# A change to a kernel

A Trainium2 kernel in raw Bass for eight cores. Each change is traced through the code before it is run; then its result is given, and at the end why.

## The inputs

The reference program's inputs, by name, type and shape, before any split over the cores:

~~~text
x: float32 [2, 2048, 512]
ctx_1024: float32 [2, 77, 512]
mask_SxS_ik1: int32 [2048, 2048]
mask_BxS2_ik0: int32 [2, 77]
L0_xattn_q_w: float32 [512, 512]
L0_xattn_q_b: float32 [512]
L0_xattn_k_w: float32 [512, 512]
L0_xattn_k_b: float32 [512]
L0_xattn_v_w: float32 [512, 512]
L0_xattn_v_b: float32 [512]
L0_xattn_o_w: float32 [512, 512]
L0_xattn_o_b: float32 [512]
L0_xattn_cq_w: float32 [512, 512]
L0_xattn_cq_b: float32 [512]
L0_xattn_ck_w: float32 [512, 512]
L0_xattn_ck_b: float32 [512]
L0_xattn_cv_w: float32 [512, 512]
L0_xattn_cv_b: float32 [512]
L0_xattn_co_w: float32 [512, 512]
L0_xattn_co_b: float32 [512]
L0_xattn_lin1_w: float32 [512, 2048]
L0_xattn_lin1_b: float32 [2048]
L0_xattn_lin2_w: float32 [2048, 512]
L0_xattn_lin2_b: float32 [512]
L0_xattn_ln1_g: float32 [512]
L0_xattn_ln1_b: float32 [512]
L0_xattn_ln2_g: float32 [512]
L0_xattn_ln2_b: float32 [512]
L0_xattn_ln3_g: float32 [512]
L0_xattn_ln3_b: float32 [512]
L1_xattn_Wq: float32 [512, 1024]
L1_xattn_bq: float32 [1024]
L1_xattn_Wk: float32 [512, 1024]
L1_xattn_bk: float32 [1024]
L1_xattn_Wv: float32 [512, 1024]
L1_xattn_bv: float32 [1024]
L1_xattn_Wo: float32 [1024, 512]
L1_xattn_bo: float32 [512]
L1_xattn_gamma: float32 [512]
L1_xattn_beta: float32 [512]
~~~

## The kernel

This version passes the check below. Parts that the changes do not touch are left out, as marked.

~~~python
from contextlib import ExitStack
import concourse.bass as bass
from concourse import mybir
F32 = mybir.dt.float32
F32R = mybir.dt.float32r
BF16 = mybir.dt.bfloat16
I32 = mybir.dt.int32
ALU = mybir.AluOpType
ACT = mybir.ActivationFunctionType
AX = mybir.AxisListType
CORES = 8
P = 128
# ... lines 13 to 15 left out
T = SHARE // P
# ... lines 17 to 28 left out
EPS = 1e-5
# ... lines 30 to 46 left out
        self.at, self.fills, self.turn, self.last = {}, [0] * 8, 0, [None] * 8
# ... lines 48 to 83 left out
class Ring:
# ... lines 85 to 88 left out
    def add(self, name, src, is_split, done, pieces=None):
# ... lines 90 to 112 left out
    def load(self, sp, name):
        u = self.index[name]
        if u >= 2:
            _, s, done, _ = self.units[u - 2]
# ... lines 117 to 122 left out
    def round(self, eng, name, parts=range(KC), copy=False):
        u = self.index[name]
        s = self.units[u][1]
        if 0 in parts and s >= 2:
            eng.wait_ge(*[x for x in self.units if x[1] == s - 2][0][2])
        for c in parts:
# ... lines 129 to 134 left out
    def rest(self, eng, name, parts=range(KC)):
        u = self.index[name]
        s = self.units[u][1]
        for c in parts:
# ... lines 139 to 154 left out
class Core:
    def __init__(self, nc, ctx, a, out):
# ... lines 157 to 160 left out
        self.banks = Banks(psum, self.sem("bank_ready"), [self.sem(f"bank{b}_read") for b in range(8)])
    def sem(self, name):
        return self.ctx.enter_context(self.nc.semaphore(name))
    def keep(self, name, shape, dt=F32):
        size = 2 if dt == BF16 else 4
        for n in shape[1:]:
            size *= n
        t = self.nc.alloc_sbuf_tensor_at(name, shape, dt, offset=self.top)
        self.top += -(-size // 32) * 32
        return t
    def at(self, name, kb, shape, dt=F32):
# ... lines 172 to 197 left out
        pair = EARLY + s // 3 * 2 + s % 3
# ... lines 199 to 209 left out
            if r == 10:
                yield "spread", j - 1
        if r == 11:
            yield "weigh", (j, 0)
            yield "weigh", (j, 1)
        if s == SLOTS - 4:
            yield "verdict", 0
    yield "sum", (JH - 1, 0)
    yield "sum", (JH - 1, 1)
    yield "sum", (JH - 1, 2)
    yield "weigh", (JH - 1, 2)
    yield "turn", JH - 1
    yield "join", (0, 0, 2)
    yield "spread", JH - 1
    yield "join", (0, 2, 3)
    yield "join", (1, 0, 3)
def cross_order(blocks, amid, ahead=0):
    pieces = 2 * blocks
    turn, weigh, product, total, norm, flip, flipped = LAGS
    late = ((("flipped", 0), flipped + pieces), *((("weigh", b), weigh + 2 * b) for b in range(blocks)),
            *((("out", p), product + p) for p in range(pieces)), (("sum", 0), total + pieces),
            (("norm", 0), norm + pieces), (("flip", 0), flip + pieces))
    for i in range(-ahead, 4 * T + flipped - 3 + pieces):
        if i + ahead < 4 * T:
            yield "score", i + ahead
        if 0 <= i - turn < 4 * T:
            yield "turn", i - turn
        yield from amid.get(i, ())
        for (what, part), lag in late:
            if i >= lag and (i - lag) % 4 == 0 and (i - lag) // 4 < T:
                yield what, ((i - lag) // 4, part)
class Setup:
# ... lines 242 to 261 stand in the diff
            pe.matmul(self.k.banks.psum[:, 7, 0:P], self.ident[:, :], self.ident[:, :], start=True, stop=True)
    def sync(self, sp):
        sp.dma_start(self.columns[:, :], self.k.a["columns"]).then_inc(self.columns_in, 16)
        sp.dma_start(self.context[:, :, :].rearrange("p c n -> p (c n)"), self.k.a["context_t"]).then_inc(
            self.context_in, 16)
COLUMN, COLUMNS = {}, 0
for _name, _n in (("q", 4), ("k", 4), ("cq", 4), ("ck", 4), ("lin1", 16), ("q1", 8), ("k1", 8)):
    COLUMN[_name] = COLUMNS
    COLUMNS += _n
class Choice:
    def __init__(self, k, setup):
        self.k, self.setup = k, setup
        self.mask = [k.at(f"mask{b}", kb, [P, T, KEYS], I32) for b, kb in enumerate((132, 140, 120, 120))]
        self.first = k.at("first_row", 128, [P, WIN], I32)
        self.differs = k.at("mask_differs", 16, [P, T, WIN])
        self.row, self.bias = k.at("window_row", 78, [1, WIN], I32), k.at("window_bias", 80, [1, WIN])
        self.least, self.bad = k.keep("least_mask", [P, NB + 2]), k.keep("bad", [P, 2])
        self.other = k.keep("fits_other", [1, 2], I32)
        self.mask_in = [k.sem(f"mask{b}_in") for b in range(NB)]
        self.row_in, self.first_in = k.sem("window_row_in"), k.sem("first_row_in")
        self.bias_made = k.sem("window_bias_made")
        self.seen, self.step = k.sem("mask_seen"), k.sem("choice_step")
    def sync_row(self, sp):
        sp.dma_start(self.row[:, :], self.k.a["mask_first"].unsqueeze(0)).then_inc(self.row_in, 16)
    def sync_first(self, sp):
        sp.dma_start(self.first[:, :], self.k.a["mask_first"].partition_broadcast(P)).then_inc(self.first_in, 16)
    def sync_mask(self, sp, b):
        sp.dma_start(self.mask[b][:, :, :].rearrange("p t n -> p (t n)"),
                     self.k.a["mask_blocks"][b * P:(b + 1) * P, :]).then_inc(self.mask_in[b], 16)
    def vector_bias(self, dve):
        dve.wait_ge(self.row_in, 16)
        dve.tensor_scalar(self.bias[:, :], self.row[:, :], 0.0, -BIG, ALU.not_equal, ALU.mult).then_inc(
            self.bias_made, 1)
# ... lines 295 to 309 left out
    def vector_decide(self, dve):
# ... lines 311 to 313 left out
        dve.scalar_tensor_tensor(self.bad[:, 1:2], self.bad[:, 0:1], 0.0, self.least[:, NB:NB + 1], ALU.is_equal,
                                 ALU.add).then_inc(self.step, 1)
        dve.wait_ge(self.step, 2)
        dve.scalar_tensor_tensor(self.bad[:, 0:1], self.least[:, NB + 1:NB + 2], 0.0, self.bad[:, 1:2],
                                 ALU.not_equal, ALU.add).then_inc(self.step, 1)
    def tensor(self, pe):
        banks = self.k.banks
        out = banks.claim(pe, "verdict")
        pe.wait_ge(self.setup.made, Setup.MADE)
# ... lines 323 to 337 left out
class Projections:
    def __init__(self, k, setup, choice):
        self.k, self.setup, self.choice = k, setup, choice
# ... lines 341 to 349 left out
        self.x_in = [k.sem(f"own_x{c}_in") for c in range(KC)]
        self.wx_in = k.sem("window_x_in")
        self.x_hi, self.x_split = k.sem("own_x_hi"), k.sem("own_x_split")
        self.wx_hi, self.wx_split = k.sem("window_x_hi"), k.sem("window_x_split")
        self.q_hi, self.k_hi = k.sem("q_hi"), k.sem("k_hi")
        self.v_row_in = k.sem("v_row_in")
        self.rows_one = k.sem("stack_rows_one")
        self.stacks_in = [k.sem(f"stacks{j}_in") for j in range(JH)]
# ... lines 358 to 369 left out
    def stack(self, sp, name, dst, parts, j):
        for part, h in enumerate(parts):
# ... lines 372 to 439 left out
    def vector_chunk(self, dve, name, hi_done, o):
# ... lines 441 to 444 left out
        dve.scalar_tensor_tensor(self.nat[name][1][:, o, :], k.banks.bank(f"{name}{o}")[:, 0:width],
                                 self.setup.columns[:, col:col + 1], self.nat[name][0][:, o, :].bitcast(F32),
                                 ALU.add, ALU.subtract).then_inc(k.banks.read_of(f"{name}{o}"), 1)
# ... lines 448 to 459 left out
    def vector_v(self, dve, t):
# ... lines 461 to 463 left out
        dve.tensor_tensor(self.v[:, t, :], k.banks.bank(f"v{t}"), self.v_row[:, :], ALU.add).then_inc(
            k.banks.read_of(f"v{t}"), 1)
class Context:
    def __init__(self, k, setup, name, heads, hd, k_units, v_units, kb, row_kb, raw_kb):
        self.k, self.setup, self.name, self.hd = k, setup, name, hd
        self.raw = {unit: k.at(f"{unit}_raw", kb8, [P, KC, BANK]) for unit, kb8 in raw_kb.items()}
        self.raw_in = {unit: k.sem(f"{unit}_raw_in") for unit in self.raw}
# ... lines 471 to 473 left out
        self.keys = k.at(f"{name}_keys", kb, [P, self.ng, CTX]) if kb else k.keep(f"{name}_keys", [P, self.ng, CTX])
        self.v = (k.at(f"{name}_values", kb + 2.5, [CTX, self.w]) if kb
                  else k.keep(f"{name}_values", [CTX, self.w]))
        self.row = k.at(f"{name}_v_row", row_kb, [CTX, self.w])
        self.row_in = k.sem(f"{name}_v_row_in")
# ... lines 479 to 519 left out
    def vector_k(self, dve, units=None):
        banks = self.k.banks
        for u in units or range(len(self.k_units)):
# ... lines 523 to 525 left out
            dve.tensor_tensor(self.keys[:, u * KC:(u + 1) * KC, :],
                              banks.bank(name)[:, 0:KC * CTX].rearrange("p (o n) -> p o n", n=CTX),
                              self.setup.columns[:, col:col + KC].unsqueeze(2).to_broadcast([P, KC, CTX]),
                              ALU.add).then_inc(banks.read_of(name), 1)
    def vector_v(self, dve):
        banks = self.k.banks
        dve.wait_ge(self.row_in, 16)
        for u in range(len(self.v_units)):
            name = f"{self.name}_v{u}"
            dve.wait_ge(banks.ready, banks.made(name))
            dve.tensor_tensor(self.v[:, u * BANK:(u + 1) * BANK], banks.bank(name)[0:CTX, :],
                              self.row[:, u * BANK:(u + 1) * BANK], ALU.add).then_inc(banks.read_of(name), 1)
class Attention:
    SCALE = float(HD0) ** -0.5
    def __init__(self, k, setup, proj, choice, context):
        self.k, self.setup, self.proj, self.choice, self.context = k, setup, proj, choice, context
# ... lines 542 to 546 left out
        self.most = [k.keep(f"minus_most{j}", [P, KC * T]) for j in range(JH)]
        self.most_row = [k.at(f"most_row{s}", 118 + s / 2, [KC * T, P], F32R) for s in range(2)]
        self.one = k.keep("inverse_sums", [P, T, KC])
        self.rows_in = [k.sem(f"most_rows{j}_in") for j in range(JH)]
        self.added, self.weighed = k.sem("weights_added"), k.sem("weighed")
        self.repeated = k.sem("inverse_repeated")
        self.hi_done, self.split = k.sem("att_hi"), k.sem("att_split")
        self.out = proj.nat["q"]
        banks = k.banks
        for what, n in attention_order():
# ... lines 557 to 580 left out
    def tensor(self, pe, join):
        banks, proj, ident = self.k.banks, self.proj, self.setup.ident
        for what, n in attention_order():
# ... lines 584 to 601 left out
            elif what == "rows":
                out = banks.claim(pe, f"m{n}")
                pe.wait_ge(self.setup.made, Setup.MADE)
# ... lines 605 to 701 left out
    def scalar_hi(self, act, j):
# ... lines 703 to 710 left out
        for half in range(2):
            cols = slice(half * SHARE // 2, (half + 1) * SHARE // 2)
            act.wait_ge(banks.read_of(f"i{j}"), banks.drained(f"i{j}") + half)
# ... lines 714 to 728 left out
    def vector_divide(self, dve, j):
# ... lines 730 to 738 left out
        for half in range(2):
            cols = slice(half * SHARE // 2, (half + 1) * SHARE // 2)
            dve.tensor_tensor(self.quotient[:, cols], self.av[:, cols], banks.bank(f"i{j}")[:, cols],
                              ALU.mult).then_inc(banks.read_of(f"i{j}"), 1)
    def lo_last(self, dve):
        j = JH - 1
        for half in range(2):
            cols = slice(half * SHARE // 2, (half + 1) * SHARE // 2)
            dve.wait_ge(self.hi_done, j + 1 + half)
# ... lines 748 to 753 left out
    def gpsimd_add(self, pool, j, o):
# ... lines 755 to 758 left out
        pool.tensor_tensor(self.both[:, o, :], self.weights[0][:, o, :], self.weights[1][:, o, :],
                           ALU.add).then_inc(self.added, 1)
class AllKeys:
    SCALE = Attention.SCALE
    def __init__(self, k, setup, proj):
        self.k, self.setup, self.out = k, setup, proj.nat["q"]
# ... lines 765 to 772 left out
        self.banks = Banks(k.banks.psum, k.sem("all_ready"), [k.sem(f"all_bank{b}_read") for b in range(8)])
# ... lines 774 to 777 left out
        for n in range(len(self.units)):
            self.banks.plan([f"s{n}_{b}" for b in range(NB)] + [f"t{n}_{b}" for b in range(NB)] + [f"o{n}"])
        self.w_in, self.x_in, self.row_in, self.mask_in = (k.sem(f"all_{n}_in") for n in ("w", "x", "v_row", "mask"))
        self.biased, self.lowest, self.exped, self.inverted, self.normed, self.hi_done = (
            k.sem(f"all_{n}") for n in ("mask_bias_made", "lowest", "exp_done", "inverted", "normed", "hi_done"))
# ... lines 783 to 798 left out
    def tensor(self, pe):
# ... lines 800 to 813 left out
        for n, (qt, o, j) in enumerate(self.units):
            rows = slice(j * HD0, (j + 1) * HD0)
            for b in range(NB):
                pe.matmul(banks.claim(pe, f"s{n}_{b}"), self.q[rows, o, qt * P:(qt + 1) * P],
                          self.keys[rows, o, b * KEYS:(b + 1) * KEYS], start=True, stop=True).then_inc(
                              banks.ready, 1)
            for b in range(NB):
                out = banks.claim(pe, f"t{n}_{b}")
                pe.wait_ge(self.normed, n + 1)
# ... lines 823 to 827 left out
            for b in range(NB):
                pe.wait_ge(banks.read_of(f"t{n}_{b}"), banks.drained(f"t{n}_{b}"))
# ... lines 830 to 847 left out
    def vector(self, dve):
        banks = self.banks
        dve.wait_ge(self.row_in, 16)
        for n, (name, b) in enumerate(self.jobs):
            for i in range(4):
                src = banks.bank(f"p{n}{i}")
                dve.wait_ge(banks.ready, banks.made(f"p{n}{i}"))
                if name == "v":
                    ins = dve.tensor_tensor(self.v[:, b * KT + i, :], src, self.v_row[:, :], ALU.add)
                else:
                    dst = self.q[:, i, :] if name == "q" else self.keys[:, i, b * KEYS:(b + 1) * KEYS]
                    col = COLUMN[name] + i
                    ins = dve.tensor_scalar(dst, src, self.setup.columns[:, col:col + 1], None, ALU.add)
                ins.then_inc(banks.read_of(f"p{n}{i}"), 1)
        for n, (qt, o, j) in enumerate(self.units):
            if o == 0 and j == 0:
                dve.wait_ge(self.mask_in, 16 * (qt + 1))
                dve.tensor_scalar(self.bias[:, :], self.mask[:, :, :].rearrange("p b n -> p (b n)"), 0.0, -BIG,
                                  ALU.not_equal, ALU.mult).then_inc(self.biased, 1)
                dve.wait_ge(self.biased, qt + 1)
            for b in range(NB):
                dve.wait_ge(banks.ready, banks.made(f"s{n}_{b}"))
                cols = slice(b * KEYS, (b + 1) * KEYS)
                dve.tensor_tensor_reduce(self.weights[:, cols], banks.bank(f"s{n}_{b}"), self.bias[:, cols],
                                         -self.SCALE, 3.0e38, ALU.add, ALU.min, self.lows[:, b:b + 1]).then_inc(
                                             banks.read_of(f"s{n}_{b}"), 1)
            for b in range(NB):
                dve.wait_ge(banks.read_of(f"s{n}_{b}"), banks.drained(f"s{n}_{b}"))
            dve.tensor_reduce(self.low[:, :], self.lows[:, :], AX.X, ALU.min).then_inc(self.lowest, 1)
            dve.wait_ge(self.exped, n + 1)
            dve.reciprocal(self.inverse[:, :], self.sum[:, :]).then_inc(self.inverted, 1)
            dve.wait_ge(self.inverted, n + 1)
            dve.tensor_scalar(self.weights[:, :], self.weights[:, :], self.inverse[:, :], None, ALU.mult).then_inc(
                self.normed, 1)
            for b in range(NB):
                dve.wait_ge(banks.ready, banks.made(f"t{n}_{b}"))
                dve.tensor_copy(self.weights_t[:, b * KT:(b + 1) * KT, :], banks.bank(f"t{n}_{b}").rearrange(
                    "p (c q) -> p c q", q=P)).then_inc(banks.read_of(f"t{n}_{b}"), 1)
            rows, cols = slice(o * HD0, (o + 1) * HD0), slice(qt * P, (qt + 1) * P)
            dve.wait_ge(self.hi_done, n + 1)
            dve.tensor_tensor(self.out[1][rows, j, cols], banks.bank(f"o{n}")[rows, 0:P],
                              self.out[0][rows, j, cols].bitcast(F32), ALU.subtract).then_inc(
                                  banks.read_of(f"o{n}"), 1)
class Tail:
# ... lines 892 to 903 stand in the diff
    def xn(self, t):
# ... lines 905 to 911 stand in the diff
            sp.dma_start(row[:, :], self.k.a[f"{self.name}_{src}"].partition_broadcast(P)).then_inc(self.rows_in, 16)
    def pool_bias(self, pool, t, before=None):
        pool.wait_ge(self.rows_in, 48)
        if before:
            pool.wait_ge(self.k.banks.ready, self.k.banks.made(before.xn(t)))
        pool.tensor_tensor(self.x[:, t, :], self.x[:, t, :], self.rows[0][:, :], ALU.add).then_inc(self.biased, 1)
    def vector(self, dve, t):
        self.vector_sum(dve, t)
        self.vector_norm(dve, t)
    def vector_sum(self, dve, t):
        banks, x = self.k.banks, self.x[:, t, :]
        dve.wait_ge(self.biased, t + 1)
        dve.wait_ge(banks.ready, banks.made(self.y(t)))
        dve.tensor_tensor(x, banks.bank(self.y(t)), x, ALU.add).then_inc(banks.read_of(self.y(t)), 1)
        dve.wait_ge(banks.read_of(self.y(t)), banks.drained(self.y(t)))
        dve.bn_stats(self.stats[t][:, :], x).then_inc(self.stats_done, 1)
        dve.wait_ge(self.stats_done, t + 1)
        dve.bn_aggr(self.mean_var[t][:, :], self.stats[t][:, :]).then_inc(self.var_done, 1)
        dve.wait_ge(self.var_done, t + 1)
        dve.scalar_tensor_tensor(x, x, self.mean_var[t][:, 0:1], self.rows[1][:, :], ALU.subtract,
                                 ALU.mult).then_inc(self.gained, 1)
# ... lines 933 to 948 stand in the diff
        pe.wait_ge(self.normed, t + 1)
        for c in range(KC):
            last = pe.transpose(out[:, c * P:(c + 1) * P], self.x[:, t, c * P:(c + 1) * P], self.setup.ident[:, :])
        last.then_inc(banks.ready, 1)
    def scalar_turned(self, act, t):
        banks = self.k.banks
        act.wait_ge(banks.ready, banks.made(self.xn(t)))
        act.activation(self.xt[0][:, :, t * P:(t + 1) * P], banks.bank(self.xn(t)).rearrange("p (c q) -> p c q", q=P),
                       ACT.Copy).then_inc(self.hi_done, 1)
    def vector_turned(self, dve, t):
        banks = self.k.banks
        dve.wait_ge(self.hi_done, t + 1)
        dve.tensor_tensor(self.xt[1][:, :, t * P:(t + 1) * P], banks.bank(self.xn(t)).rearrange("p (c q) -> p c q", q=P),
                          self.xt[0][:, :, t * P:(t + 1) * P].bitcast(F32), ALU.subtract).then_inc(
                              banks.read_of(self.xn(t)), 1)
    def vector_all(self, dve):
        for what, t in (("norm", 0), ("norm", 1), ("turned", 0), ("norm", 2), ("turned", 1), ("norm", 3),
                        ("turned", 2), ("turned", 3)):
            if what == "norm":
                self.vector(dve, t)
            else:
                self.vector_turned(dve, t)
    def wait_turned(self, pe, tiles=range(T)):
        banks = self.k.banks
        for t in tiles:
            pe.wait_ge(banks.read_of(self.xn(t)), banks.drained(self.xn(t)))
# ... lines 975 to 981 stand in the diff
        name, w = self.tail.y(t), k.ring.of("o")
        out = k.banks.claim(pe, name) if 0 in chunks else k.banks.bank(name)
        for c in chunks:
            pe.wait_ge(self.att.split, c + 1)
            if t == 0:
                k.ring.wait_split(pe, "o", c)
            last = product(pe, out, [h[:, c, t * P:(t + 1) * P] for h in self.att.out],
                           [h[:, c, :] for h in w], c == 0, c == KC - 1)
        return last
# ... lines 991 to 997 stand in the diff
                begun = t < self.EARLY and not again
                self.part(pe, t, range(KC - 1 if begun else 0, KC)).then_inc(self.k.banks.ready, 1)
class Cross:
    def __init__(self, k, setup, name, heads, hd, context, before, tail, q_units, o_units, q_kb, at, kd_kb, sc_kb,
                 pt_kb, small_kb, mask_kb=None, amid=None, filler=None):
        self.k, self.setup, self.name, self.hd, self.context = k, setup, name, hd, context
        self.before, self.tail, self.q_units, self.o_units, self.masked = before, tail, q_units, o_units, mask_kb is not None
        self.ng, self.hg = heads * hd // P, P // hd
        self.gb = self.ng // 4
        self.filler = filler
        self.order = lambda ahead=0: cross_order(self.gb, amid, ahead)
        self.scale = float(hd) ** -0.5
        self.q = k.halves_at(f"{name}_q", q_kb, [P, self.ng, SHARE])
        self.att = at
        self.kd = k.halves_at(f"{name}_kd", kd_kb, [P, self.ng, self.hg * CTX])
        self.sc = [k.at(f"{name}_weights{s}", sc_kb + 4.9375 * s, [P, heads, CTX]) for s in range(2)]
        self.pt = [k.at(f"{name}_weights_t{s}", pt_kb + 8 * s, [CTX, heads, P]) for s in range(2)]
        self.top, self.neg, self.sums, self.inverse = (
            k.at(f"{name}_{n}", small_kb + i / 4, [P, T * heads])
            for i, n in enumerate(("max", "neg_max", "sums", "inverse")))
        self.zeroed, self.kd_hi, self.kd_split = (k.sem(f"{name}_kd_{n}") for n in ("zeroed", "hi", "split"))
        self.q_hi, self.maxed, self.negated, self.inverted, self.weighted, self.att_hi = (
            k.sem(f"{name}_{n}") for n in ("q_hi", "maxed", "negated", "inverted", "weighted", "att_hi"))
        if self.masked:
            self.one_row = k.at("one_row", mask_kb, [1, P], F32R)
            self.mask_i = k.at("context_mask", mask_kb + 0.5, [1, CTX], I32)
            self.mask_row = k.at("mask_row", mask_kb + 0.8125, [1, 4, CTX], F32R)
            self.mask_in, self.mask_made = k.sem("context_mask_in"), k.sem("mask_row_made")
    def plan(self):
        banks = self.k.banks
        for o in range(self.ng):
            if o == 2:
                banks.plan([self.before.xn(T - 1)])
            banks.plan([f"{self.name}_q{o}_0"])
        for what, n in self.order():
            if what == "score":
                banks.plan([f"{self.name}_s{n}"], (n % 3,))
            elif what == "turn":
                banks.plan([f"{self.name}_p{n}"], (3 + n % 2,))
            elif what == "query":
                banks.plan([f"{self.name}_q{n}_1"], (5 + n % 3,))
            elif what == "key":
                self.filler.plan_k((n,), (6 + n,))
            elif what == "weigh":
                banks.plan([f"{self.name}_o{n[0]}{n[1]}"], (5,))
            elif what == "out" and n[1] == 2 * self.gb - 1:
                banks.plan([self.tail.y(n[0])], (6 + n[0] % 2,))
            elif what == "flip" and self.filler:
                t = n[0]
                if t == T - 2:
                    self.filler.plan_v((0, 1), (3, 4))
                if t < T - 1:
                    banks.plan([self.tail.xn(t)], (t,))
    def gpsimd_zero(self, pool):
        for h in self.kd:
            pool.memset(h[:, :, :].bitcast(F32), 0.0).then_inc(self.zeroed, 1)
        if self.masked:
            pool.memset(self.one_row[:, :].bitcast(F32), 1.0).then_inc(self.zeroed, 1)
    def blocks(self, h):
        rows = slice(h * self.hd, (h + 1) * self.hd)
        return [d[rows, :, h * CTX:(h + 1) * CTX] for d in self.kd], self.context.keys[rows, :, :]
    def scalar_kd(self, act):
        banks = self.k.banks
        act.wait_ge(self.zeroed, 2)
        for u in range(len(self.context.k_units)):
            name = f"{self.context.name}_k{u}"
            act.wait_ge(banks.read_of(name), banks.drained(name))
# ... lines 1065 to 1073 stand in the diff
            pool.wait_ge(self.kd_split, h + 1)
    def vector_mask(self, dve):
        dve.wait_ge(self.mask_in, 16)
        for h in range(4):
            dve.tensor_scalar(self.mask_row[:, h, :], self.mask_i[:, :], 0.0, -BIG, ALU.is_equal,
                              ALU.mult).then_inc(self.mask_made, 1)
    def query(self, pe, o, half):
        k = self.k
        unit, oo = self.q_units[o // KC], o % KC
        w, cols = k.ring.of(unit), slice(half * SHARE // 2, (half + 1) * SHARE // 2)
        if o == 0:
            self.before.wait_turned(pe, range(half * T // 2, (half + 1) * T // 2))
        out = k.banks.claim(pe, f"{self.name}_q{o}_{half}")
        for c in range(KC):
            if oo == 0 and half == 0:
                k.ring.wait_split(pe, unit, c)
            last = product(pe, out[:, cols], [h[:, c, oo * P:(oo + 1) * P] for h in w],
                           [h[:, c, cols] for h in self.before.xt], c == 0, c == KC - 1)
        last.then_inc(k.banks.ready, 1)
    def tensor_q(self, pe):
        for o in range(self.ng):
            if o == 2:
                self.before.turn(pe, T - 1)
            self.query(pe, o, 0)
    def tensor(self, pe):
        k, banks, name = self.k, self.k.banks, self.name
        pe.wait_ge(self.kd_split, self.hg)
        if self.masked:
            pe.wait_ge(self.mask_made, 4)
            pe.wait_ge(self.zeroed, 3)
        for what, n in self.order():
            if what == "score":
                t, g = divmod(n, 4)
# ... lines 1107 to 1110 left out
                for m in range(self.gb):
                    o = g * self.gb + m
                    if t % 2 == 0:
                        q = f"{name}_q{o}_{t // 2}"
                        pe.wait_ge(banks.read_of(q), banks.drained(q))
                    cols = slice(m * self.hg * CTX, (m + 1) * self.hg * CTX)
# ... lines 1117 to 1131 left out
            elif what == "weigh":
# ... lines 1133 to 1140 left out
                for o in range(4):
                    for h in range(self.hg):
                        head = (b * 4 + o) * self.hg + h
# ... lines 1144 to 1147 left out
            elif what == "flip" and self.filler:
                if n[0] == T - 2:
                    self.filler.tensor_v(pe)
                if n[0] < T - 1:
                    self.tail.turn(pe, n[0])
            elif what == "out":
                t, piece = n
                out = banks.claim(pe, self.tail.y(t)) if piece == 0 else banks.bank(self.tail.y(t))
# ... lines 1156 to 1165 left out
    def scalar_q(self, act, o, half):
        banks, name = self.k.banks, f"{self.name}_q{o}_{half}"
        act.wait_ge(banks.ready, banks.made(name))
        col = COLUMN["cq" if self.name == "cross" else "q1"] + o
        cols = slice(half * SHARE // 2, (half + 1) * SHARE // 2)
        act.activation(self.q[0][:, o, cols], banks.bank(name)[:, cols], ACT.Identity,
                       bias=self.setup.columns[:, col:col + 1]).then_inc(self.q_hi, 1)
    def vector_q(self, dve, o, half):
        banks, name = self.k.banks, f"{self.name}_q{o}_{half}"
        dve.wait_ge(self.q_hi, half * self.ng + o + 1)
        col = COLUMN["cq" if self.name == "cross" else "q1"] + o
        cols = slice(half * SHARE // 2, (half + 1) * SHARE // 2)
        dve.scalar_tensor_tensor(self.q[1][:, o, cols], banks.bank(name)[:, cols], self.setup.columns[:, col:col + 1],
                                 self.q[0][:, o, cols].bitcast(F32), ALU.add, ALU.subtract).then_inc(
                                     banks.read_of(name), 1)
    def scalar(self, act):
        banks, name = self.k.banks, self.name
        for what, n in self.order(SCALAR_AHEAD):
# ... lines 1184 to 1208 left out
            elif what == "flip" and self.filler:
                if n[0] < T - 1:
                    self.tail.scalar_turned(act, n[0])
    def vector(self, dve, between):
# ... lines 1213 to 1216 left out
        for what, n in self.order(VECTOR_AHEAD):
# ... lines 1218 to 1248 left out
            elif what == "sum":
                self.tail.vector_sum(dve, n[0])
            elif what == "norm":
                self.tail.vector_norm(dve, n[0])
            elif what == "flipped" and self.filler and n[0] < T - 2:
                self.tail.vector_turned(dve, n[0])
            between(what, n)
    def gpsimd(self, pool, between):
# ... lines 1257 to 1263 left out
        for what, n in self.order():
# ... lines 1265 to 1269 left out
            elif what == "norm":
                self.tail.pool_rstd(pool, n[0])
            between(what, n)
class Feed:
    RING = 3
    def __init__(self, k, setup, before, tail):
        self.k, self.setup, self.before, self.tail = k, setup, before, tail
        self.h = k.halves_at("hidden", 62, [P, NF, SHARE])
        self.raw = k.at("hidden_raw", 126, [P, self.RING, SHARE])
        self.hi_done, self.split, self.used = k.sem("hidden_hi"), k.sem("hidden_split"), k.sem("lin2_used")
        k.banks.plan([before.xn(T - 1)], (2,))
        k.banks.plan([f"h{o}" for o in range(NF)], (5, 6, 7, 0, 1, 2, 3, 4) * 2)
        tail.plan_ends()
# ... lines 1283 to 1302 left out
    def tensor_down(self, pe):
        k = self.k
        for f in range(4):
            w = k.ring.of(f"lin2_{f}")
            for t in range(T):
                out = k.banks.claim(pe, self.tail.y(t)) if f == 0 else k.banks.bank(self.tail.y(t))
                for c in range(KC):
                    if t == 0:
                        k.ring.wait_split(pe, f"lin2_{f}", c)
                        pe.wait_ge(self.split, f * KC + c + 1)
                    last = product(pe, out, [h[:, f * KC + c, t * P:(t + 1) * P] for h in self.h],
                                   [h[:, c, :] for h in w], f == 0 and c == 0, f == 3 and c == KC - 1)
                if f == 3:
                    last.then_inc(k.banks.ready, 1)
                    if t > 0:
                        self.tail.turn(pe, t - 1)
            if f < 3:
                last.then_inc(self.used, 1)
    def scalar(self, act, f):
        banks = self.k.banks
        for o in range(f * KC, (f + 1) * KC):
            bias = self.setup.columns[:, COLUMN["lin1"] + o:COLUMN["lin1"] + o + 1]
            act.wait_ge(banks.ready, banks.made(f"h{o}"))
            act.activation(self.h[0][:, o, :], banks.bank(f"h{o}"), ACT.Relu, bias=bias).then_inc(self.hi_done, 1)
            if o >= self.RING:
                act.wait_ge(self.split, o - self.RING + 1)
            act.activation(self.raw[:, o % self.RING, :], banks.bank(f"h{o}"), ACT.Relu, bias=bias).then_inc(
                banks.read_of(f"h{o}"), 1)
    def gpsimd(self, pool, between):
        banks = self.k.banks
        for o in range(NF):
            between(o)
            pool.wait_ge(self.hi_done, o + 1)
            pool.wait_ge(banks.read_of(f"h{o}"), banks.drained(f"h{o}"))
            pool.tensor_tensor(self.h[1][:, o, :], self.raw[:, o % self.RING, :], self.h[0][:, o, :].bitcast(F32),
                               ALU.subtract).then_inc(self.split, 1)
def build(nc, a, out):
    with ExitStack() as ctx:
        k = Core(nc, ctx, a, out)
        ready = k.banks.ready
# ... lines 1343 to 1351 stand in the diff
        rows0, rows1 = ([k.at(f"rows{s}_{n}", kb + 2 * i, [P, D]) for i, n in enumerate(("bias", "gain", "shift"))]
                        for s, kb in enumerate((24, 37)))
        xt = k.halves_at("x_t", 46, [P, KC, SHARE])
        c0 = Context(k, setup, "c0", H0, HD0, ["ck"], ["cv"], 0, 150, {"ck": 132, "cv": 140})
        c1 = Context(k, setup, "c1", H1, HD1, ["k1_0", "k1_1"], ["v1_0", "v1_1"], 30, 0,
                     {"v1_0": 116, "v1_1": 124})
        banks = k.banks
        choice = Choice(k, setup)
        proj = Projections(k, setup, choice)
        att = Attention(k, setup, proj, choice, c0)
        everywhere = AllKeys(k, setup, proj)
        tail1 = Tail(k, setup, "ln1", k.stream, rows0, xt)
        join = Join(k, att, tail1)
        tail2 = Tail(k, setup, "ln2", k.stream, rows1, xt)
        cross = Cross(k, setup, "cross", H0, HD0, c0, tail1, tail2, ["cq"], ["co"], 62, att.out, 78, 88, 98, 114,
                      amid={1: (("key", 0),), 2: (("keyed", 0), ("key", 1)), 3: (("keyed", 1),),
                            **{4 + o: (("query", o),) for o in range(4)}}, filler=c1)
        cross.plan()
        tail3 = Tail(k, setup, "ln3", k.stream, rows0, xt)
        feed = Feed(k, setup, tail2, tail3)
        tail4 = Tail(k, setup, "ln4", k.stream, rows1, None)
        second = Cross(k, setup, "second", H1, HD1, c1, tail3, tail4, ["q1_0", "q1_1"], ["o1_0", "o1_1"], 62,
                       k.halves_at("second_att", 94, [P, 8, SHARE]), 132, 142, 0, 126, 43,
                       amid={o: (("query", o),) for o in range(8)})
        second.plan()
        assert k.top <= k.region, (k.top, k.region)
        def until(name):
            return ready, banks.made(name)
        last_tile = T - 1
        for name, split, done in (
                ("q", 1, until("q3")), ("k", 1, until("k3")), ("v", 1, until(f"v{WT - 1}")), ("o", 1, until(tail1.y(last_tile))), ("cq", 1, until("cross_q3_1")),
                ("k1_0", 0, until("c1_k0")), ("k1_1", 0, until("c1_k1")), ("co", 1, until(tail2.y(last_tile))),
                ("lin1_0", 1, until("h3")),
# ... lines 1385 to 1388 left out
            pieces = [k.sem(f"{name}_piece{c}_in") for c in range({"q": KC, "k": 2}[name])] if name in ("q", "k") else None
            k.ring.add(name, a["weights"][WEIGHT[name]], split, done, pieces)
        ring = k.ring
        stream_in = k.sem("stream_in")
        stored = k.sem("stored")
        def tensor_rest(pe, again):
            join.tensor(pe, again)
            cross.tensor_q(pe)
            cross.tensor(pe)
            feed.tensor_up(pe)
            feed.tensor_down(pe)
            second.tensor_q(pe)
            second.tensor(pe)
        def scalar_rest(act):
            cross.scalar_kd(act)
            for t in range(T):
                tail1.scalar_turned(act, t)
            for o in range(cross.ng):
                cross.scalar_q(act, o, 0)
            cross.scalar(act)
            tail2.scalar_turned(act, T - 1)
            ring.round(act, "lin1_1")
            for f in range(4):
                feed.scalar(act, f)
                if f == 2:
                    second.scalar_kd(act)
# ... lines 1415 to 1422 left out
            for o in range(second.ng):
                second.scalar_q(act, o, 0)
            second.scalar(act)
        def vector_rest(dve):
            tail1.vector_all(dve)
            for o in range(cross.ng):
                cross.vector_q(dve, o, 0)
# ... lines 1430 to 1434 left out
            cross.vector(dve, between)
# ... lines 1436 to 1438 left out
            second.vector_mask(dve)
# ... lines 1440 to 1442 left out
            for o in range(second.ng):
                second.vector_q(dve, o, 0)
# ... lines 1445 to 1447 left out
            second.vector(dve, between)
        with nc.Block() as block:
            @block.sync
            def _(sp):
# ... lines 1452 to 1489 left out
                tail1.sync_rows(sp)
# ... lines 1491 to 1507 left out
                sp.wait_ge(tail1.normed, T)
# ... lines 1509 to 1511 left out
                sp.dma_start(second.mask_i[:, :], a["context_mask"]).then_inc(second.mask_in, 16)
                for f in range(2, 4):
                    ring.load(sp, f"lin1_{f}")
                sp.wait_ge(tail2.normed, T)
# ... lines 1516 to 1520 left out
                for t in range(T):
                    sp.wait_ge(tail4.normed, t + 1)
# ... lines 1523 to 1525 left out
            def _(pe):
# ... lines 1527 to 1540 left out
            def _(act):
# ... lines 1542 to 1578 left out
            def _(dve):
# ... lines 1580 to 1612 left out
                        choice.vector_differs(dve)
                    if s in (36, 37, 40):
                        choice.vector_look(dve, (36, 37, 40).index(s))
                    if s == 41:
                        choice.vector_decide(dve)
                choice.vector_other(dve)
                att.vector_invert(dve, JH - 1)
                att.vector_divide(dve, JH - 1)
                att.lo_last(dve)
                with dve.If(choice.told(dve, 0)):
                    vector_rest(dve)
                with dve.Else():
                    dve.wait_ge(att.split, JH + 1)
                    everywhere.vector(dve)
                    everywhere.wait_done(dve)
                    vector_rest(dve)
            @block.gpsimd
            def _(pool):
                setup.gpsimd(pool)
                for j in range(JH):
                    proj.gpsimd_rows(pool, j)
                for j in range(JH - 1):
                    for o in range(KC):
                        att.gpsimd_add(pool, j, o)
                    if j > 0:
                        att.lo(pool, j - 1)
                ring.rest(pool, "o")
                ring.rest(pool, "cq")
                att.lo(pool, JH - 2)
                pool.wait_ge(stream_in, 16)
                for t in range(T):
                    tail1.pool_bias(pool, t)
                with pool.If(choice.told(pool, 1)):
# ... lines 1646 to 1654 stand in the diff
                    if what == "score" and n == 2:
                        tail2.pool_bias(pool, T - 1, tail1)
                    if what == "score" and 5 <= n < 9:
                        ring.rest(pool, "co", (n - 5,))
                    if what == "score" and n >= 10 and n % 2 == 0:
                        ring.rest(pool, "lin1_0", ((n - 10) // 2,))
                cross.gpsimd(pool, between)
                ring.rest(pool, "lin1_0", (KC - 1,))
                ring.rest(pool, "lin1_1")
                def between(o):
                    if 1 <= o < 1 + T:
                        tail3.pool_bias(pool, o - 1, tail2)
# ... lines 1667 to 1673 stand in the diff
                ring.rest(pool, "q1_1")
                for t in range(T - 1):
                    tail4.pool_bias(pool, t, tail3)
                def between(what, n):
                    if what == "score" and n == 2:
                        tail4.pool_bias(pool, T - 1, tail3)
                    if what == "score" and 4 <= n < 12:
                        ring.rest(pool, f"o1_{n // 4 - 1}", (n % 4,))
                second.gpsimd(pool, between)
UNIT_NAMES = ["q", "k", "v", "o", "cq", "ck", "cv", "co"] + [f"{m}_{f}" for m in ("lin1", "lin2") for f in range(4)] \
    + [f"{m}1_{u}" for m in "qkvo" for u in range(2)]
WEIGHT = {name: n for n, name in enumerate(UNIT_NAMES)}
def kernel(**inputs):
    import numpy as np
    import concourse.bacc as bacc
    from concourse.bass_utils import run_bass_kernel_spmd
    first = {n[9:]: np.asarray(v) for n, v in inputs.items() if n.startswith("L0_xattn_")}
    second = {n[9:]: np.asarray(v) for n, v in inputs.items() if n.startswith("L1_xattn_")}
    def rows_first(w):
        return w.reshape(-1, P, w.shape[1]).transpose(1, 0, 2).reshape(P, -1)
    units = []
    for n in ("q", "k", "v"):
        units.append(rows_first(first[f"{n}_w"]))
    units.append(first["o_w"].reshape(KC, JH, HD0, D).transpose(0, 2, 1, 3).reshape(P, -1))
    for n in ("cq", "ck", "cv", "co"):
        units.append(rows_first(first[f"{n}_w"]))
    for f in range(4):
        units.append(rows_first(first["lin1_w"][:, f * BANK:(f + 1) * BANK]))
    for f in range(4):
        units.append(rows_first(first["lin2_w"][f * BANK:(f + 1) * BANK]))
    for n in ("Wq", "Wk", "Wv"):
        for u in range(2):
            units.append(rows_first(second[n][:, u * BANK:(u + 1) * BANK]))
    for u in range(2):
        units.append(rows_first(second["Wo"][u * BANK:(u + 1) * BANK]))
    shared = {"weights": np.ascontiguousarray(np.stack(units))}
    columns = [first["q_b"], first["k_b"], first["cq_b"], first["ck_b"], first["lin1_b"], second["bq"], second["bk"]]
    shared["columns"] = np.ascontiguousarray(np.concatenate([c.reshape(-1, P).T for c in columns], axis=1))
    shared.update(v_b=first["v_b"], cv_b=first["cv_b"], v1_b=second["bv"])
    for name, rows in (("ln1", (first["o_b"], first["ln1_g"], first["ln1_b"])),
                       ("ln2", (first["co_b"], first["ln2_g"], first["ln2_b"])),
                       ("ln3", (first["lin2_b"], first["ln3_g"], first["ln3_b"])),
                       ("ln4", (second["bo"], second["gamma"], second["beta"]))):
        for part, row in zip(("bias", "gain", "shift"), rows):
            shared[f"{name}_{part}"] = row
# ... lines 1719 to 1741 left out
~~~

## The check

Each version is built for the chip and then run in the instruction-level simulator with its race detector on. The run must end, and the outputs must be finite and agree with the reference within bounds. A version can fail by a data race, a semaphore race, a deadlock, NaN or inf, wrong values, a read of memory that it has not written, or a refusal by the build. The simulator fills memory that was never written with NaN and refuses most reads of bytes that still belong to an earlier tile.

## Change 1, to the kernel above

~~~diff
--- before.py
+++ after.py
@@ -242,20 +242,18 @@
     def __init__(self, k):
         self.k = k
         self.ident, self.ones = k.keep("ident", [P, P]), k.keep("ones", [P, HD0])
-        self.half = k.keep("minus_half", [P, 1])
         self.columns = k.keep("bias_columns", [P, COLUMNS])
         self.context = k.keep("context_t", [P, KC, CTX])
         self.made = k.sem("constants_made")
         self.columns_in, self.context_in = k.sem("columns_in"), k.sem("context_in")
     def gpsimd(self, pool):
         pool.memset(self.ident[:, :], 0.0).then_inc(self.made, 1)
-        pool.memset(self.half[:, :], -0.5).then_inc(self.made, 1)
         pool.memset(self.ones[:, :], 1.0).then_inc(self.made, 1)
         pool.wait_ge(self.made, 1)
         pool.affine_select(out=self.ident[:, :], in_=self.ident[:, :], compare_op=ALU.not_equal, fill=1.0,
                            base=0, pattern=[[-1, P]], channel_multiplier=1).then_inc(self.made, 1)
         pool.wait_ge(self.made, self.MADE)
-    MADE = 4
+    MADE = 3
     def tensor_warm(self, pe):
         pe.wait_ge(self.made, self.MADE)
         for n in range(WARM):
@@ -892,12 +890,12 @@
     def __init__(self, k, setup, name, stream, rows, xt):
         self.k, self.setup, self.name, self.x, self.rows, self.xt = k, setup, name, stream, rows, xt
         self.stats = k.stats
-        self.mean_var, self.var_eps, self.rstd = k.mean_var, k.var_eps, k.rstd
+        self.mean_var, self.rstd = k.mean_var, k.rstd
         self.rows_in = k.sem(f"{name}_rows_in")
         self.biased, self.stats_done, self.var_done = (
             k.sem(f"{name}_{n}") for n in ("residual_biased", "stats_done", "variance_done"))
-        self.rstd_steps, self.gained, self.normed = (
-            k.sem(f"{name}_{n}") for n in ("rstd_steps", "gained", "normed"))
+        self.rstd_done, self.gained, self.normed = (
+            k.sem(f"{name}_{n}") for n in ("rstd_done", "gained", "normed"))
         self.hi_done = k.sem(f"{name}_xt_hi")
     def y(self, t):
         return f"{self.name}_y{t}"
@@ -905,7 +903,7 @@
         return f"{self.name}_x{t}"
     ENDS = ("y", 0), ("y", 1), ("x", 0), ("y", 2), ("x", 1), ("y", 3), ("x", 2)
     def plan_ends(self, at=None):
-        for what, t in self.ENDS:
+        for what, t in at or self.ENDS:
             self.k.banks.plan([self.y(t) if what == "y" else self.xn(t)], at and [at[what, t]])
     def sync_rows(self, sp):
         for row, src in zip(self.rows, ("bias", "gain", "shift")):
@@ -933,16 +931,13 @@
     def vector_norm(self, dve, t):
         x = self.x[:, t, :]
         dve.wait_ge(self.gained, t + 1)
-        dve.wait_ge(self.rstd_steps, 2 * t + 2)
+        dve.wait_ge(self.rstd_done, t + 1)
         dve.scalar_tensor_tensor(x, x, self.rstd[t][:, :], self.rows[2][:, :], ALU.mult, ALU.add).then_inc(
             self.normed, 1)
     def pool_rstd(self, pool, t):
         pool.wait_ge(self.var_done, t + 1)
-        pool.tensor_scalar(self.var_eps[t][:, :], self.mean_var[t][:, 1:2], EPS, None, ALU.add).then_inc(
-            self.rstd_steps, 1)
-        pool.wait_ge(self.rstd_steps, 2 * t + 1)
-        pool.tensor_tensor(self.rstd[t][:, :], self.var_eps[t][:, :], self.setup.half[:, :], ALU.pow).then_inc(
-            self.rstd_steps, 1)
+        pool.tensor_scalar(self.rstd[t][:, :], self.mean_var[t][:, 1:2], EPS, -0.5, ALU.add, ALU.pow).then_inc(
+            self.rstd_done, 1)
     def turn(self, pe, t):
         banks = self.k.banks
         out = banks.claim(pe, self.xn(t))
@@ -975,7 +970,7 @@
 class Join:
     def __init__(self, k, att, tail):
         self.k, self.att, self.tail = k, att, tail
-        tail.plan_ends({("y", 0): 0, ("y", 1): 1, ("x", 0): 2, ("y", 2): 3, ("x", 1): 4, ("y", 3): 5, ("x", 2): 6})
+        tail.plan_ends({("y", 0): 0, ("y", 1): 1, ("y", 2): 3, ("y", 3): 5, ("x", 0): 2, ("x", 1): 4, ("x", 2): 6})
         k.banks.turn = 7
     def part(self, pe, t, chunks):
         k = self.k
@@ -991,7 +986,7 @@
     EARLY = 2
     def tensor(self, pe, again):
         pe.wait_ge(self.att.split, JH + 1)
-        for what, t in self.tail.ENDS:
+        for what, t in (*(("y", t) for t in range(T)), *(("x", t) for t in range(T - 1))):
             if what == "x":
                 self.tail.turn(pe, t)
             else:
@@ -1065,9 +1060,9 @@
         for h in range(self.hg):
             (hi, _), src = self.blocks(h)
             act.activation(hi, src, ACT.Copy).then_inc(self.kd_hi, 1)
-    def gpsimd_kd(self, pool):
+    def gpsimd_kd(self, pool, parts):
         pool.wait_ge(self.zeroed, 2)
-        for h in range(self.hg):
+        for h in parts:
             pool.wait_ge(self.kd_hi, h + 1)
             (hi, lo), src = self.blocks(h)
             pool.tensor_tensor(lo, src, hi.bitcast(F32), ALU.subtract).then_inc(self.kd_split, 1)
@@ -1343,9 +1338,8 @@
         raw = [k.keep(f"weights_raw{s}", [P, KC, BANK]) for s in range(2)]
         halves = [[k.keep(f"weights_{h}{s}", [P, KC, BANK], F32R) for h in ("hi", "lo")] for s in range(2)]
         k.ring = Ring(raw, halves, *([k.sem(f"unit_{n}{s}") for s in range(2)] for n in ("loaded", "hi", "split")))
-        k.stats, k.mean_var, k.var_eps, k.rstd = (
-            [k.keep(f"{n}{t}", [P, w]) for t in range(T)]
-            for n, w in (("stats", 6), ("mean_var", 2), ("var_eps", 1), ("rstd", 1)))
+        k.stats, k.mean_var, k.rstd = ([k.keep(f"{n}{t}", [P, w]) for t in range(T)]
+                                       for n, w in (("stats", 6), ("mean_var", 2), ("rstd", 1)))
         k.region = (nc.sbuf_usable_end - REGION_KB * KB) // 32 * 32
         setup = Setup(k)
         k.stream = k.at("stream", 16, [P, T, D])
@@ -1646,9 +1640,10 @@
                     everywhere.wait_done(pool)
                 pool.wait_ge(att.split, JH + 1)
                 cross.gpsimd_zero(pool)
-                cross.gpsimd_kd(pool)
                 for t in range(T):
                     tail1.pool_rstd(pool, t)
+                    if 0 < t < 3:
+                        cross.gpsimd_kd(pool, (2 * t - 2, 2 * t - 1))
                 for t in range(T - 1):
                     tail2.pool_bias(pool, t, tail1)
                 def between(what, n):
@@ -1667,7 +1662,7 @@
                     if o == 6:
                         second.gpsimd_zero(pool)
                     if o == 12:
-                        second.gpsimd_kd(pool)
+                        second.gpsimd_kd(pool, range(second.hg))
                 feed.gpsimd(pool, between)
                 for t in range(T):
                     tail3.pool_rstd(pool, t)
~~~

### Trace

1. Hunks in order.
- `Setup`: `half` and its memset go, `MADE` becomes 3.
- `Tail.__init__`: `var_eps` goes, `rstd_steps` becomes `rstd_done`.
- `plan_ends`: iterates `at or self.ENDS`.
- `vector_norm`, `pool_rstd`: one `tensor_scalar` (add, pow) on Pool, one increment per tile.
- `Join.__init__`: the dict is reordered; banks per name stay 0,1,3,5 for y and 2,4,6 for x.
- `Join.tensor`: y0..y3, then x0..x2.
- `gpsimd_kd`: takes `parts`.
- `build`: the `var_eps` buffers go.
- Pool block: `cross.gpsimd_kd` is split between `pool_rstd` calls; the second call passes `range(second.hg)`.

2. Constants. The increments of `made` are ident memset 1, ones memset 2, affine_select 3. `MADE = 3` equals the total. Could the wait for 1 be met by the ones memset before ident lands? Both are Pool instructions; the Trainium skill (GPSIMD Engine Reference) says each core starts an instruction only after its own share of the previous one, so an instruction completed on all cores implies the earlier one completed. The ident memset therefore precedes a value of 1. `tensor_warm`, `tensor` and "rows" all wait on `Setup.MADE`, so they cover all three writes.

3. Is `half` or `var_eps` still read somewhere? The printed uses of both were in `pool_rstd`, and the diff replaces both. Printed code holds no other reader. Some lines of other classes are left out; nothing printed points to a use there.

4. `pool.tensor_scalar(rstd[t], mean_var[t][:, 1:2], EPS, -0.5, ALU.add, ALU.pow)`. The input is a [128,1] fp32 SBUF column, the output is a [128,1] fp32 SBUF tile, both scalars are immediates, and PSUM is not touched. Result: (var + 1e-5)^-0.5, the same quantity as add followed by pow with a column of -0.5. Pow already runs on Pool in the tensor-tensor form, and two-operation `tensor_scalar` is the form `vector_bias` uses on DVE. The Trainium skill does not say which ALU operations Pool accepts in this combined form, so a small build risk remains. The intermediate is no longer stored, so the removed same-engine wait between add and pow has nothing left to order.

5. Count of `rstd_done`. Tile 0: Pool waits `var_done` ≥ 1, increments to 1, and DVE waits for 1. Tile 2: 3 and 3. Tile 3: 4 and 4. Each tail owns its semaphore. Could the value t+1 arrive from a later tile? Pool issues tiles in order, one increment each, and it completes in order by step 2's fact. It cannot.

6. Reuse of `rstd[t]` across tails. Tail2's write waits tail2 `var_done`, which follows tail2 `biased`. That `pool_bias` waits `made(tail1.xn(t))`; the transpose waits tail1 `normed` ≥ t+1, which is the completed read of `rstd[t]`. For `mean_var[t]`, tail1's Pool read ends before `rstd_done` t+1, and hence before `normed` t+1 and tail2's `bn_aggr`. Both reuses are ordered.

7. Plan order against PE order. `ready` is one cumulative count, so planned order must equal issue order. Iterating the new dict gives y0,y1,y2,y3,x0,x1,x2. `Join.tensor` with T=4 issues y0,y1,y2,y3,x0,x1,x2. With N increments earlier, y3 is N+4, x0 is N+5 and x2 is N+7. Then `cross.plan` has q0, q1, `before.xn(3)`, q2, q3; `tensor_q` issues the same. Does Feed still match? It calls `plan_ends()` with `at` None, hence `ENDS` y0,y1,x0,y2,x1,y3,x2; `tensor_down` at f=3 issues y0, y1, x0, y2, x1, y3, x2. Counts agree in both.

8. Banks. All seven names have distinct banks, so the per-bank predecessor of each is unchanged. `turn` is still set to 7 afterwards. y2 and y3 are now issued before x0, but `part` still claims them when chunk 0 is included; t=2,3 use range(0,4). y0 and y1 were claimed by the early join pieces (0,0,2) and (1,0,3), and with `again` False only chunk 3 remains. `claim`'s body is left out, though its bank arguments did not change.

9. Does the new order close a cycle? y0..y3 need `att.split` ≥ 5 and the split "o" unit, neither of which depends on tail1. DVE runs norm0, norm1, then turned0, which needs `hi_done` 1 from ACT, which needs x0, which needs `normed` 1 and PE past y3. y3 needs nothing from turned0. norm2 follows, x1 needs `normed` 2, turned1 follows, then norm3, and x2 needs `normed` 3. `query(0, 0)` waits for tiles 0 and 1. x3 needs `normed` 4, available before turned2. No cycle forms. Unit "o" is released by `until(tail1.y(3))`, which picks up the new count N+4, by which time all o products are complete since y3 is the last of them.

10. Head count for `gpsimd_kd`. `cross.hg = P // HD0`. The fourth output chunk is ready at `split` ≥ c+1, with JH+1 increments including two halves for the last, and `JH * HD0` fills 128 rows in the `o_w` reshape (`KC, JH, HD0, D`). The AllKeys code indexes `rows` by o (a chunk of KC) and output chunk by j. With KC=4 this gives JH=4, HD0=32, hg=4. Loop: t=1 gives (0,1), t=2 gives (2,3). All four heads are written once; `kd_hi` waits are 1,2,3,4 and `kd_split` ends at 4, which `Cross.tensor` requires. For `second` the range is its full hg.

11. Pool order: rstd0, rstd1, kd 0 and 1, rstd2, kd 2 and 3, rstd3. Could kd block rstd2? It waits for ACT's `scalar_kd`, first in `scalar_rest`, which needs `zeroed` 2 (issued before this loop) and context-key drains, not tail1. Could rstd block kd for ever? rstd2 needs DVE's sum of tile 2, after turned0, supplied in step 9; PE needs `kd_split` only after `tensor_q`. Neither closes a ring.

12. Are the later kd reads still of live bytes? c0 is built with kb=0, so `if kb else k.keep` puts its keys in kept memory, away from the c1 value row at 0. The kd halves start at 78 KB, with q below in 62 to 78; their zeroing keeps its place. The hidden tile reuses that range only after cross, and PE's `kd_split` ≥ 4 precedes its cross products. The delayed writes stay inside their lifetime.

13. Memory only shrinks by small kept tiles, so `k.top <= k.region` is not strained.

14. Weighing: no count, bank or lifetime breaks. The riskiest new access is DVE's read of bank 3 for y2 under the reordered `ready` count, closed by `dve.wait_ge(banks.ready, banks.made(self.y(t)))` with matching plan and issue orders. The remaining doubt is the operand form of pow on Pool. The forecast is a pass.

Verdict before the run: it passes the check (chance of passing: 85 in 100).

### Result

The version was refused by the build.

~~~text
AssertionError: tensor_scalar on nc.gpsimd: op0=add and op1=pow must each be one of bypass, add, subtract, mult, max, min, is_equal, is_gt, is_ge, is_le, is_lt, the Pool engine's TENSOR_SCALAR op set (neuron-cc: NCC_IXCG966 "Instruction engine check failed (Pool)"; a bit-vector op pair is a Vector-engine-only form there, NCC_IBIR766). not_equal and the bit-vector ops run on nc.vector.tensor_scalar; divide, pow, mod and abs_max on neither engine's tensor_scalar
  line 1734, in kernel: build(nc, given, out)
  line 1623, in build: @block.gpsimd
  line 1644, in _: tail1.pool_rstd(pool, t)
  line 939, in pool_rstd: pool.tensor_scalar(self.rstd[t][:, :], self.mean_var[t][:, 1:2], EPS, -0.5, ALU.add, ALU.pow).then_inc(
~~~

## Trying a fix

The message refuses `op1=pow` in Pool's `tensor_scalar`. Its chain runs from line 1644, `tail1.pool_rstd(pool, t)`, to line 939, where the change folded the add of `EPS` and the power -0.5 into one instruction. The message bars pow from `tensor_scalar` on both engines, so moving the instruction to DVE would not help. Step 4 saw only a small risk. The kernel before the change built pow as Pool's `tensor_tensor`, with the column `half` as exponent. This repair supplies that column, its memset and `MADE` = 4, and two ordered steps: increments 2t+1 and 2t+2 of `rstd_done`. The add can write `rstd[t]` and pow can work in place, so `var_eps` stays removed. All tails share `pool_rstd`; no other printed `tensor_scalar` uses pow.

~~~diff
--- before.py
+++ after.py
@@ -243,4 +243,5 @@
         self.k = k
         self.ident, self.ones = k.keep("ident", [P, P]), k.keep("ones", [P, HD0])
+        self.half = k.keep("minus_half", [P, 1])
         self.columns = k.keep("bias_columns", [P, COLUMNS])
         self.context = k.keep("context_t", [P, KC, CTX])
@@ -249,4 +250,5 @@
     def gpsimd(self, pool):
         pool.memset(self.ident[:, :], 0.0).then_inc(self.made, 1)
+        pool.memset(self.half[:, :], -0.5).then_inc(self.made, 1)
         pool.memset(self.ones[:, :], 1.0).then_inc(self.made, 1)
         pool.wait_ge(self.made, 1)
@@ -254,5 +256,5 @@
                            base=0, pattern=[[-1, P]], channel_multiplier=1).then_inc(self.made, 1)
         pool.wait_ge(self.made, self.MADE)
-    MADE = 3
+    MADE = 4
     def tensor_warm(self, pe):
         pe.wait_ge(self.made, self.MADE)
@@ -932,10 +934,13 @@
         x = self.x[:, t, :]
         dve.wait_ge(self.gained, t + 1)
-        dve.wait_ge(self.rstd_done, t + 1)
+        dve.wait_ge(self.rstd_done, 2 * t + 2)
         dve.scalar_tensor_tensor(x, x, self.rstd[t][:, :], self.rows[2][:, :], ALU.mult, ALU.add).then_inc(
             self.normed, 1)
     def pool_rstd(self, pool, t):
         pool.wait_ge(self.var_done, t + 1)
-        pool.tensor_scalar(self.rstd[t][:, :], self.mean_var[t][:, 1:2], EPS, -0.5, ALU.add, ALU.pow).then_inc(
+        pool.tensor_scalar(self.rstd[t][:, :], self.mean_var[t][:, 1:2], EPS, None, ALU.add).then_inc(
+            self.rstd_done, 1)
+        pool.wait_ge(self.rstd_done, 2 * t + 1)
+        pool.tensor_tensor(self.rstd[t][:, :], self.rstd[t][:, :], self.setup.half[:, :], ALU.pow).then_inc(
             self.rstd_done, 1)
     def turn(self, pe, t):
~~~

Both Pool forms stood in the passing kernel. The wait for 2t+1 orders the add before the in-place pow, and DVE reads only at 2t+2, after both writes. The earlier tail's read of `rstd[t]` still precedes `var_done`. `made` totals 4 again, and kept memory stays below the original's. The refusal stopped the build early, so the new order of the y and x products and the split `gpsimd_kd` are untested; their recounted orders match, which favours a pass. Chance of passing: 88 in 100.

The patched version failed with a data race.

~~~text
RaceCondition: Serialization hazard (Pool instruction with Q7 core 4 reading SBUF partitions 64-79 then Pool instruction with Q7 core 0 reading SBUF partitions 64-79): the earlier instruction is Pool instruction #54 and engine Pool is only synchronized with Pool instructions through #53 when the current instruction issues; two Q7 cores both reading, or both writing, the same 16 SBUF partitions at the same time can corrupt data and hang the Pool engine (seen on trn2 hardware). Make the Pool engine wait for the earlier instruction's completion before it issues the current one.
Earlier instruction:
I-13029 :  PL TensorTensor wait:S[ln1_rstd_done]>=5 out=[dt.float32@rstd2_65_set:[[1, 128], [1, 1]]] in=[dt.float32@rstd2_65_set:[[1, 128], [1, 1]], dt.float32@minus_half_69_set:[[1, 128], [1, 1]]] op=AluOpType.pow  update:S[ln1_rstd_done]++1
Current instruction:
[cut]
~~~

### A second try, on top of the first

The refusal of pow is gone, and a fault that it hid now shows. The earlier instruction, Pool's #54, is the pow on `rstd2`, over 128 partitions, whose core 4 reads 64-79. The current instruction is cut from the message; a core 0 reading 64-79 means a start at partition 64. By the code that is head 2 of `cross`, rows 64 to 95, first in `cross.gpsimd_kd(pool, (2, 3))`. Its preceding waits, `zeroed` and `kd_hi`, cover no rstd, hence synchronization only through #53. Before the change, the end-of-head wait for `kd_split` 2 stood right before head 2; the split put the pow between. Pool must wait for the pow's increment, 2t+2 of `rstd_done`, before each part. `second.gpsimd_kd` stays unsplit: head 0 keeps core alignment, and each later head follows a `kd_split` wait.

~~~diff
--- before.py
+++ after.py
@@ -1649,4 +1649,5 @@
                     tail1.pool_rstd(pool, t)
                     if 0 < t < 3:
+                        pool.wait_ge(tail1.rstd_done, 2 * t + 2)
                         cross.gpsimd_kd(pool, (2 * t - 2, 2 * t - 1))
                 for t in range(T - 1):
~~~

At t=1 Pool waits for 4 and at t=2 for 6, exactly the counts after the pow of that tile, so #54 has completed before head 2 issues. Both increments come earlier on Pool itself, so the wait cannot deadlock. Inside each part and after it, the `kd_split` waits order Pool. What directly follows the last pow, `tail2.pool_bias`, works on all 128 partitions with matching cores. The later phases of the new order are still unproven by a run. Chance of passing: 89 in 100.

The patched version passed the check.

The run confirms both forms and the added wait in the simulator, not on a chip. The patch cures both faults. It gives up the one-instruction rstd and the removal of `half`, but keeps `var_eps` out, the new product order and the split. "before each part" is too wide: only part (2, 3) needs the wait. At t=1 head 0 meets matching cores and head 1 follows a `kd_split` wait, so that wait adds order; no run tested it alone.

## Why change 1 failed

The rule of the first fault comes from the build's message: both operations of a `tensor_scalar` must belong to the set of the engine that runs it. Before the change the exponent came in as a tensor.

The second rule is about Pool's cores. They are counted from the operand's start partition, so a full-height instruction and one that starts at row 64 send different cores to the same rows. Pool's program order does not keep those cores apart; a wait on the earlier instruction's completion does. The unsplit loop had one before every later head.

On a chip. The build refuses this version, so no program exists and nothing reaches a chip.

On a chip. The build refuses this version, so no program exists and nothing reaches a chip.

The trace in hindsight. Step 4 went wrong. It visited the right line, yet it left the point as "a small build risk". It leaned on two precedents that do not carry over: `pow` in the `tensor_tensor` form, which is another instruction, and the two-operation form in `vector_bias`, which runs on DVE with `ALU.not_equal, ALU.mult`. The message puts `not_equal` outside Pool's set, so the second precedent shows that the engines differ.

The printed code gave a sign: the old kernel kept a [128, 1] tile of -0.5, a second buffer and an extra wait to use `pow` through `tensor_tensor`, while its Pool `tensor_scalar` in `pool_rstd` had one operation.

Step 11 missed the second fault. It asked whether the interleaved Pool calls could block one another, but not which core reads which rows when heads 2 and 3 follow `pool_rstd` of tile 2. Step 2 holds, but it concerns each core's own share and says nothing of two different cores on the same rows.

Step 10 misread the `o_w` reshape. After `transpose(0, 2, 1, 3)` the 128 rows are `KC * HD0`, and `JH` goes to the free dimension. It also called the fourth output chunk ready at `split` ≥ c+1, which is 4 and by its own count covers only one of the last chunk's two halves; `Join.tensor` waits for `JH + 1`. Neither slip bears on the two faults.

To carry over. When a change folds two Pool instructions into one `tensor_scalar`, check each operation against the set that Pool's `tensor_scalar` accepts; `pow` in `tensor_tensor`, or a two-operation form on DVE, does not show that it is legal.
